# A change to a kernel

A Trainium2 kernel in Tile. Each change is traced through the code before it is run; then its result is given, and at the end why.

## The inputs

From the reference program:

~~~python
kernel_name = 'mk_adj_resnorm_d2_adj_512_afa544'
def setup_inputs(seed: int = 0):
    np.random.seed(seed)
    _w = jnp.asarray
    def _rec_inputs():
        import jax
        import jax.numpy as jnp
        _gk = jax.random.key(seed)
        x = -0.0002928 + 1 * jax.random.normal(jax.random.fold_in(_gk, 1), (64, 256, 512), jnp.float32)
        _a = jax.random.bernoulli(jax.random.fold_in(_gk, 2), 0.125, (256, 256))
        _af = _a.astype(jnp.float32)
        adj = _af
        return x, adj
    x, adj = _rec_inputs()
    def _L0_gnn_setup():
        import jax, jax.numpy as jnp
        import numpy as np
        B, N, D, H = (4, 2048, 512, 8)
        HD = D // H
        key = jax.random.key(seed)
        ks = jax.random.split(key, 10)
        x = jax.random.normal(ks[0], (B, N, D), dtype=jnp.float32)
        adj = (jax.random.uniform(ks[1], (N, N)) < 0.1).astype(jnp.float32)
        s = 1.0 / np.sqrt(D)
        Wq = jax.random.normal(ks[2], (D, D), dtype=jnp.float32) * s
        Wk = jax.random.normal(ks[3], (D, D), dtype=jnp.float32) * s
        Wv = jax.random.normal(ks[4], (D, D), dtype=jnp.float32) * s
        Wo = jax.random.normal(ks[5], (D, D), dtype=jnp.float32) * s
        bq = jnp.zeros((D,), jnp.float32)
        bk = jnp.zeros((D,), jnp.float32)
        bv = jnp.zeros((D,), jnp.float32)
        bo = jnp.zeros((D,), jnp.float32)
        return {'x': x, 'adj': adj, 'Wq': Wq, 'bq': bq, 'Wk': Wk, 'bk': bk, 'Wv': Wv, 'bv': bv, 'Wo': Wo, 'bo': bo}
    _L0_gnn_all = _L0_gnn_setup()
    _L0_gnn_in = {k: v for k, v in _L0_gnn_all.items() if k in ('Wq', 'bq', 'Wk', 'bk', 'Wv', 'bv', 'Wo', 'bo', )}
    del _L0_gnn_all
    def _L1_gnn_setup():
        import jax, jax.numpy as jnp
        import numpy as np
        B, N, D, O = (8, 4096, 512, 512)
        key = jax.random.key(seed)
        k1, k2, k3, k4 = jax.random.split(key, 4)
        x = jax.random.normal(k1, (B, N, D), dtype=jnp.float32)
        adj = jax.random.uniform(k2, (N, N), dtype=jnp.float32)
        weight = jax.random.normal(k3, (D, O), dtype=jnp.float32) * 0.02
        bias = jax.random.normal(k4, (O,), dtype=jnp.float32) * 0.02
        return {'x': x, 'adj': adj, 'weight': weight, 'bias': bias}
    _L1_gnn_all = _L1_gnn_setup()
    _L1_gnn_in = {k: v for k, v in _L1_gnn_all.items() if k in ('weight', 'bias', )}
    del _L1_gnn_all
    return {
        "x": x,
        "adj": adj,
        "L0_gnn_Wq": _L0_gnn_in["Wq"],
        "L0_gnn_bq": _L0_gnn_in["bq"],
        "L0_gnn_Wk": _L0_gnn_in["Wk"],
        "L0_gnn_bk": _L0_gnn_in["bk"],
        "L0_gnn_Wv": _L0_gnn_in["Wv"],
        "L0_gnn_bv": _L0_gnn_in["bv"],
        "L0_gnn_Wo": _L0_gnn_in["Wo"],
        "L0_gnn_bo": _L0_gnn_in["bo"],
        "L1_gnn_weight": _L1_gnn_in["weight"],
        "L1_gnn_bias": _L1_gnn_in["bias"],
    }
~~~

## The kernel

This version passes the check below.

~~~python
import math
from contextlib import ExitStack
import concourse.bass as bass
import concourse.tile as tile
from concourse import mybir
from concourse.masks import make_identity
F32 = mybir.dt.float32
F32R = mybir.dt.float32r
I32 = mybir.dt.int32
AF = mybir.ActivationFunctionType
OP = mybir.AluOpType
AX = mybir.AxisListType
P = 128
H = 8
EPS = 1e-5
FINE = 4096.0
RHO = 4095 / 4096
CUT = 4096 / 4095 * (1 - 2.0 ** -13)
MASKED = -1000000000.0
RANGE = 1e15
def tile_adj_resnorm(tc, x, adj, wq, bq, wk, bk, wv, bv, wo, bo, w1, b1, out):
    good = fast(tc, x, adj, wq, bq, wk, bk, wv, bv, wo, bo, w1, b1, out)
    with tc.If(good < P):
        general(tc, x, adj, wq, bq, wk, bk, wv, bv, wo, bo, w1, b1, out)
def fast(tc, x, adj, wq, bq, wk, bk, wv, bv, wo, bo, w1, b1, out):
    nc = tc.nc
    B, N, D = x.shape
    HD = D // H
    DC = D // P
    NC = N // P
    NP = B // 2
    HF = D // 2
    assert B % 2 == 0 and B > 4 and D == 512 and N == 256 and HD == 64
    qscale = 1.0 / math.sqrt(HD)
    xc = x.rearrange("(t b) (c p) d -> t b c p d", b=2, p=P)
    xb = x.rearrange("(t b) (m i) (d q j) -> t d q i (b m) j", b=2, i=32, d=DC, q=4)
    xr = x.rearrange("(t b) (c p) d -> t p b c d", b=2, p=P)
    outr = out.rearrange("(t b) (c p) d -> t b p c d", b=2, p=P)
    ctx = ExitStack()
    pool = lambda name, bufs, **kw: ctx.enter_context(tc.tile_pool(name=name, bufs=bufs, **kw))
    cpool = pool("consts", 1)
    one = pool("one", 1)
    two = pool("two", 2)
    four = pool("four", 4)
    wring = pool("wr", 6)
    scratch = pool("scratch", 1, space=bass.MemoryType.DRAM)
    small = pool("small", 2)
    ps_at = pool("ps_at", 5, space=bass.MemoryType.PSUM)
    ps_mm = pool("ps_mm", 3, space=bass.MemoryType.PSUM)
    XC, XF, XP, R, Q, K, V, E, SM, O, SET, HL, ST, LN = ({} for _ in range(14))
    RAW, SCRATCH, W = {}, {}, {}
    def load_x(p, i):
        if p < NP:
            t = XC[p, i] = four.tile([P, D], F32, name="x")
            for q in range(4):
                nc.sync.dma_start(t[q * 32:(q + 1) * 32].rearrange("i (m j) -> i m j", j=32), xb[p, i, q])
    def load_r(p):
        if p < NP:
            t = two.tile([P, 2, NC, D], F32, name="r")
            nc.sync.dma_start(t, xr[p])
            R[p] = [t[:, b] for b in range(2)]
    def by_partition(b, name):
        t = cpool.tile([P, DC], F32, name=name)
        nc.sync.dma_start(t, b.rearrange("(c p) -> p c", p=P))
        return t
    def on_all(b, name):
        t = cpool.tile([P, D], F32, name=name)
        nc.sync.dma_start(t, b.partition_broadcast(P))
        return t
    STAGES = [("v", 0), ("qk1", 0), ("qk0", 1)]
    for p in range(1, NP):
        STAGES += [("v", p), ("qk1", p), ("o", p - 1), *([("qk0", p + 1)] if p + 1 < NP else []), ("l", p - 1)]
    STAGES += [("o", NP - 1), ("l", NP - 1)]
    ended = [0]
    def ring(name):
        return [wring.tile([P, 2, 2, D], F32R, name="wr") for _ in range(3)]
    def load_w(stage):
        name, p = stage
        if stage not in W and not (p == NP - 1 and name in "ol"):
            W[stage] = ring(name)
            for i in range(3):
                nc.gpsimd.dma_start(W[stage][i], SCRATCH[name, i])
    def end_stage():
        ended[0] += 1
        if ended[0] + 1 < len(STAGES) and ended[0] > 1:
            load_w(STAGES[ended[0] + 1])
    def split(raw, parts):
        high, low, diff = parts
        nc.scalar.activation(high, raw, AF.Copy, scale=CUT)
        nc.vector.scalar_tensor_tensor(low, high.bitcast(F32), -RHO, raw, op0=OP.mult, op1=OP.add)
        nc.vector.scalar_tensor_tensor(diff, high.bitcast(F32), -1 / FINE, low.bitcast(F32), op0=OP.mult, op1=OP.add)
        nc.scalar.activation(low, low.bitcast(F32), AF.Copy, scale=FINE / RHO)
    def keep(name, i, k, part):
        if (name, i) not in SCRATCH:
            SCRATCH[name, i] = scratch.tile([P, 2, 2, D], F32, name=f"{name}{i}")
        to = SCRATCH[name, i] if k is None else SCRATCH[name, i][:, k // 2, k % 2]
        nc.sync.dma_start(to, part.bitcast(F32))
    def split_in_ring(stage, k):
        name, p = stage
        if k == 0:
            W[stage] = ring(name)
        t = [w[:, k // 2, k % 2] for w in W[stage]]
        if name == "v":
            split(RAW["v", k], t)
        else:
            g, which = int(name[2]), "qk"[k // 2]
            raw = RAW[which][:, 2 * (k % 2):2 * (k % 2) + 2, g * HF:(g + 1) * HF]
            split(raw, [u.rearrange("p (k e) -> p k e", k=2) for u in t])
        if k == DC - 1:
            for i in range(3):
                keep(name, i, None, W[stage][i])
    def split_aside(name, k):
        t = [four.tile([P, D], F32R, name="sh") for _ in range(3)]
        split(RAW[name, k], t)
        for i in range(3):
            keep(name, i, k, t[i])
    ones = cpool.tile([P, 32], F32, name="ones")
    nc.gpsimd.memset(ones, 1.0)
    rows0 = []
    for i in range(4):
        t = four.tile([P, D], F32, name="o")
        nc.sync.dma_start(t, xc[0, i // 2, i % 2])
        rows0.append(t)
    for which, w in (("q", wq), ("k", wk)):
        RAW[which] = two.tile([P, DC, D], F32, name="r")
        nc.scalar.dma_start(RAW[which][:, :, 0:HF], w.rearrange("(c p) e -> p c e", p=P)[:, :, 0:HF])
    ident = one.tile([P, P], F32, name="z")
    make_identity(nc, ident)
    nc.scalar.activation(small.tile([P, 1], F32, name="table"), ones[:, 0:1], AF.Exp)
    bq_s, bk_s = by_partition(bq, "bq"), by_partition(bk, "bk")
    for k in range(DC):
        RAW["v", k] = four.tile([P, D], F32, name="sh")
        nc.sync.dma_start(RAW["v", k], wv[k * P:(k + 1) * P])
    for which, w in (("q", wq), ("k", wk)):
        nc.scalar.dma_start(RAW[which][:, :, HF:], w.rearrange("(c p) e -> p c e", p=P)[:, :, HF:])
    adj_s = two.tile([P, NC, N], F32, name="vc")
    nc.sync.dma_start(adj_s, adj.rearrange("(c p) m -> p c m", p=P))
    for i in range(4):
        load_x(1, i)
    for k in range(DC):
        RAW["o", k] = four.tile([P, D], F32, name="sl")
        nc.sync.dma_start(RAW["o", k], wo[k // 2 * HF:(k // 2 + 1) * HF].rearrange("(h a i) e -> a h i e", h=4, a=2)[k % 2])
    bv_s = cpool.tile([P, DC], F32, name="bv")
    for d in range(DC):
        nc.sync.dma_start(bv_s[:, d:d + 1], bv.rearrange("(g h a i u) -> g a h i u", h=4, a=2, i=32, u=1)[d // 2, d % 2])
    bo_s, b1_s = on_all(bo, "bo"), on_all(b1, "b1")
    for k in range(DC):
        RAW["l", k] = four.tile([P, D], F32, name="sd")
        nc.sync.dma_start(RAW["l", k], w1[k * P:(k + 1) * P])
    power = cpool.tile([P, 2], F32, name="power")
    nc.gpsimd.memset(power, -0.5)
    adjT = cpool.tile([P, NC, N], F32R, name="adjT")
    mask = adjT.bitcast(F32)
    acc = cpool.tile([P, 2, N // 32], F32, name="acc")
    def adj_t():
        pt = ps_mm.tile([P, NC, N], F32, name="mm")
        for mc in range(NC):
            for c in range(NC):
                nc.tensor.transpose(pt[:, mc, c * P:(c + 1) * P], adj_s[:, c, mc * P:(mc + 1) * P], ident)
        nc.vector.tensor_copy(adjT, pt)
        square = two.tile([P, NC, N], F32, name="vc")
        nc.vector.tensor_tensor(square, adj_s, adj_s, op=OP.mult)
        nc.vector.tensor_tensor(square, square, adj_s, op=OP.not_equal)
        nc.vector.memset(acc, 0.0)
        nc.vector.tensor_reduce(acc[:, 0, 0:1], square, AX.XY, OP.max)
        nc.vector.tensor_scalar(acc, acc, RANGE * RANGE, None, op0=OP.mult)
    def bv_wo():
        wide = one.tile([P, DC, P], F32, name="z")
        nc.vector.tensor_copy(wide, bv_s[:, :, None].to_broadcast([P, DC, P]))
        pm = ps_mm.tile([P, D], F32, name="mm")
        for d in range(DC):
            nc.tensor.matmul(pm, wide[:, d, :], RAW["o", d], start=d == 0, stop=d == DC - 1)
        nc.vector.tensor_tensor(bo_s, bo_s, pm, op=OP.add)
    def x_first(i):
        if i == 0:
            for d in range(DC):
                if d % 2 == 0:
                    t = one.tile([P, 2, D], F32, name=f"e{2 + d // 2}")
                XF[0, d] = t[:, d % 2]
        pt = ps_mm.tile([P, DC, P], F32, name="mm")
        for d in range(DC):
            nc.tensor.transpose(pt[:, d, :], rows0[i][:, d * P:(d + 1) * P], ident)
        for d in range(DC):
            to = XF[0, d][:, i * P:(i + 1) * P]
            if d % 2:
                nc.scalar.activation(to, pt[:, d], AF.Copy)
            else:
                nc.vector.tensor_copy(to, pt[:, d])
    def x_t(p, k):
        if p < NP:
            XF[p, k] = two.tile([P, D], F32, name="xT")
            nc.vector.transpose(XF[p, k], XC.pop((p, k)))
            load_x(p + 1, k)
    def x_high(p, k):
        if p < NP:
            XP[p, k] = [four.tile([P, D], F32R, name=n) for n in ("high", "low", "diff")]
            nc.scalar.activation(XP[p, k][0], XF[p, k], AF.Copy, scale=CUT)
    def rest(parts, a):
        high, low, diff = parts
        nc.vector.scalar_tensor_tensor(low, high.bitcast(F32), -RHO, a, op0=OP.mult, op1=OP.add)
        nc.vector.scalar_tensor_tensor(diff, low.bitcast(F32), -FINE, high.bitcast(F32), op0=OP.mult, op1=OP.add)
    def x_rest(p, k):
        if p < NP:
            rest(XP[p, k], XF.pop((p, k)) if p else XF[p, k])
    def set_high(name, p, b, half, a):
        free = p == NP - 1 and (name, half) != ("o", 0) and (name, b) != ("l", 1)
        names = ("high", "low", "diff") if free else ("sh", "sl", "sd")
        t = SET[name, p, b, half] = [four.tile([P, 2, N], F32R, name=n) for n in names]
        nc.scalar.activation(t[0], a, AF.Copy, scale=CUT)
    def o_high(p, b, g):
        if 0 <= p < NP:
            set_high("o", p, b, g, O[p, b, g])
    def o_rest(p, b, g):
        if 0 <= p < NP:
            rest(SET["o", p, b, g], O.pop((p, b, g)))
    def operands(name, p, j, k):
        cols = slice(j * P, (j + 1) * P)
        if name == "v":
            pairs = [(XP[p, k][i][:, cols], W["v", p][i][:, k // 2, k % 2]) for i in range(3)]
        elif name in "qk":
            g, c = divmod(j, 2)
            if p == 0 and g == 0:
                return [(RAW[name][:, k, cols], XF[p, k])]
            e = slice(c * P, (c + 1) * P)
            w = [t[:, "qk".index(name)].rearrange("p s (k e) -> p (s k) e", k=2)[:, k, e] for t in W[f"qk{g}", p]]
            pairs = [(w[i], XP[p, k][i]) for i in range(3)]
        else:
            b, c = divmod(j, 2)
            t = SET[name, p, b, k // 2]
            pairs = [(t[i][:, k % 2, c * P:(c + 1) * P], W[name, min(p, NP - 2)][i][:, k // 2, k % 2]) for i in range(3)]
        return [pairs[i] for i in (1, 0, 2)]
    def product(name, p, j):
        pm = ps_mm.tile([P, D], F32, name="mm")
        pairs = [operands(name, p, j, k) for k in range(DC)]
        n = len(pairs[0])
        for i in range(n):
            for k in range(DC):
                nc.tensor.matmul(pm, *pairs[k][i], start=i == 0 and k == 0, stop=i == n - 1 and k == DC - 1)
        scale = RHO if n == 3 else 1.0
        b, c = divmod(j, 2)
        if name in "ol":
            r = R[p][b][:, c]
            if c == 0:
                ST[p, name, b] = two.tile([P, 2], F32, name="sums")
            nc.vector.scalar_tensor_tensor(r, pm, scale, r, op0=OP.mult, op1=OP.add, accum_out=ST[p, name, b][:, c:c + 1])
        elif name == "v":
            if c == 0:
                V[p, b] = two.tile([P, NC, D], F32, name="v")
            nc.scalar.activation(V[p, b][:, c], pm, AF.Copy, scale=scale)
        else:
            T, bias = (K, bk_s) if name == "k" else (Q, bq_s)
            if c == 0:
                T[p, b] = two.tile([P, 2, 2, N], F32, name=name + "T")
            nc.scalar.activation(T[p, b][:, c].rearrange("p b i -> p (b i)"), pm, AF.Identity, bias=bias[:, j:j + 1], scale=scale)
    def values(p, g, between=()):
        if not 0 <= p < NP:
            for f, *args in between:
                f(*args)
            return
        at = ps_at.tile([P, 2, N], F32, name="at")
        for b in range(2):
            sm = SM.pop((p, g, b))
            for h in range(4):
                nc.tensor.matmul(at[h * 32:(h + 1) * 32, b, :], ones, sm[:, h % 2, h // 2, :], start=True, stop=True)
        zc = one.tile([P, 2, N], F32, name="zc")
        nc.scalar.activation(zc, at, AF.Copy)
        for f, *args in between:
            f(*args)
        vc = []
        for b in range(2):
            at = ps_at.tile([P, 2, N], F32, name="at")
            for a in range(2):
                for kc in range(NC):
                    for h in range(4):
                        col = g * HF + h * HD + a * 32
                        nc.tensor.matmul(at[h * 32:(h + 1) * 32, a, :], V[p, b][:, kc, col:col + 32],
                                         E[p, g, b, kc][:, h % 2, h // 2, :], start=kc == 0, stop=kc == NC - 1)
            vc.append(two.tile([P, 2, N], F32, name="vc"))
            nc.scalar.activation(vc[b], at, AF.Copy)
        n = 2 * N // 32
        z = one.tile([P, 2 * N], F32, name="z")
        nc.vector.transpose(z, zc.rearrange("p b n -> p (b n)"))
        z1 = z.rearrange("p (j k) -> p j k", k=32)[:, :, 0]
        rz = small.tile([P, n], F32, name="rz")
        nc.vector.reciprocal(rz, z1)
        rs = one.tile([P, 2, N], F32, name="zc")
        nc.vector.transpose(rs.rearrange("p b n -> p (b n)"), rz[:, :, None].to_broadcast([P, n, 32]))
        seen = small.tile([P, n], F32, name="seen")
        nc.gpsimd.tensor_tensor(seen, rz, z1, op=OP.add)
        total = acc.rearrange("p b j -> p (b j)")
        nc.gpsimd.tensor_tensor(total, total, seen, op=OP.add)
        for b in range(2):
            O[p, b, g] = four.tile([P, 2, N], F32, name="o")
            nc.vector.tensor_tensor(O[p, b, g], vc[b], rs[:, b, None].to_broadcast([P, 2, N]), op=OP.mult)
    def scores(p, g):
        if not 0 <= p < NP:
            return
        for b in range(2):
            for kc in range(NC):
                sc = [ps_at.tile([P, 2, N], F32, name="at") for s in range(2)]
                for a in range(2):
                    for s in range(2):
                        r = slice(s * HD, (s + 1) * HD)
                        nc.tensor.matmul(sc[s][:, a, :], K[p, g][r, a, b, kc * P:(kc + 1) * P], Q[p, g][r, a, b, :],
                                         start=True, stop=True)
                e = E[p, g, b, kc] = one.tile([P, 2, 2, N], F32, name=f"e{2 * b + kc}")
                for s in range(2):
                    nc.scalar.activation(e[:, s], sc[s], AF.Exp, scale=qscale)
    def masked(p, g, b, kc):
        if 0 <= p < NP:
            e = E[p, g, b, kc].rearrange("p s a n -> p (s a) n")
            nc.vector.tensor_tensor(e, e, mask[:, kc:kc + 1, :].to_broadcast([P, 4, N]), op=OP.mult)
    def summed(p, g, b):
        if 0 <= p < NP:
            sm = SM[p, g, b] = two.tile([P, 2, 2, N], F32, name="sm")
            nc.vector.tensor_tensor(sm, E[p, g, b, 0], E[p, g, b, 1], op=OP.add)
    def masks(p, g, b):
        return [(masked, p, g, b, 0), (masked, p, g, b, 1), (summed, p, g, b)]
    def biased(p, b, bias):
        if 0 <= p < NP:
            nc.vector.tensor_tensor(R[p][b], R[p][b], bias[:, None, :].to_broadcast([P, NC, D]), op=OP.add)
    def with_bo(p, b):
        biased(p, b, bo_s)
    def with_b1(p, b):
        biased(p, b, b1_s)
    def mean(p, name, b):
        if 0 <= p < NP:
            t = LN[p, name, b] = [small.tile([P, 2], F32, name=n) for n in ("mean", "squares", "rstd", "less")]
            nc.vector.tensor_scalar(t[0], ST.pop((p, name, b)), -1 / D, None, op0=OP.mult)
    def squared(p, name, j):
        if 0 <= p < NP:
            b, c = divmod(j, 2)
            t = LN[p, name, b]
            waste = one.tile([P, D], mybir.dt.bfloat16, name="waste")
            nc.scalar.activation(waste, R[p][b][:, c], AF.Square, bias=t[0][:, c:c + 1], accum_out=t[1][:, c:c + 1])
    def inverse(p, name, b):
        if 0 <= p < NP:
            t = LN[p, name, b]
            nc.vector.tensor_scalar(t[1], t[1], 1 / D, EPS, op0=OP.mult, op1=OP.add)
            nc.gpsimd.tensor_tensor(t[2], t[1], power, op=OP.pow)
    def less(p, name, b):
        if 0 <= p < NP:
            t = LN[p, name, b]
            nc.vector.tensor_tensor(t[3], t[0], t[2], op=OP.mult)
    def normed(p, name, j):
        if 0 <= p < NP:
            b, c = divmod(j, 2)
            t, r = LN[p, name, b], R[p][b][:, c]
            nc.scalar.activation(r, r, AF.Identity, scale=t[2][:, c:c + 1], bias=t[3][:, c:c + 1])
            if name == "l":
                if p == NP - 1:
                    nc.sync.dma_start(outr[p, b, :, c], r)
                elif c:
                    nc.sync.dma_start(outr[p, b], R[p][b])
                if j == 3:
                    load_r(p + 2)
    def hl_high(p, b, half):
        if 0 <= p < NP:
            t = HL[p, b, half] = two.tile([P, 2, NC, HF], F32R, name="hl")
            nc.scalar.activation(t[:, 0], R[p][b][:, :, half * HF:(half + 1) * HF], AF.Copy)
    def hl_low(p, b, half):
        if 0 <= p < NP:
            t = HL[p, b, half]
            nc.vector.tensor_tensor(t[:, 1], R[p][b][:, :, half * HF:(half + 1) * HF], t[:, 0].bitcast(F32), op=OP.subtract)
    def adj_x(p, b, half):
        if 0 <= p < NP:
            t = HL.pop((p, b, half))
            pm = ps_mm.tile([P, 2, N], F32, name="mm")
            for j in range(2):
                for mc in range(NC):
                    for i in range(2):
                        nc.tensor.matmul(pm[:, j, :], t[:, i, mc, j * P:(j + 1) * P], adjT[:, mc, :],
                                         start=mc == 0 and i == 0, stop=mc == NC - 1 and i == 1)
            set_high("l", p, b, half, pm)
            rest(SET["l", p, b, half], pm)
    def do(*tasks):
        for t in tasks:
            for f, *args in (t if isinstance(t, list) else [t]):
                f(*args)
    def block(name, p, j):
        if 0 <= p < NP:
            product(name, p, j)
    def stage_end(p):
        if 0 <= p < NP:
            end_stage()
    def first(w):
        q, n = w - 1, w + 1
        values(q, 1, [(squared, q - 1, "l", 2), (squared, q - 1, "l", 3)])
        scores(w, 0)
        do((inverse, q - 1, "l", 1), masks(w, 0, 0),
           (o_high, q, 0, 1), (o_high, q, 1, 1), (block, "v", w, 0), (o_rest, q, 0, 1), (o_rest, q, 1, 1),
           (less, q - 1, "l", 1), masks(w, 0, 1),
           (block, "v", w, 1), (normed, q - 1, "l", 2), (normed, q - 1, "l", 3),
           (with_bo, q, 0), (with_bo, q, 1),
           (block, "v", w, 2), (x_t, n, 0), (block, "v", w, 3), (x_t, n, 1), (stage_end, w),
           (block, "q", w, 2), (block, "k", w, 2), (block, "q", w, 3), (block, "k", w, 3), (stage_end, w),
           (x_high, n, 0), (x_high, n, 1),
           (block, "o", q, 0), (x_rest, n, 0), (x_t, n, 2), (x_high, n, 2),
           (block, "o", q, 1), (mean, q, "o", 0), (squared, q, "o", 0), (squared, q, "o", 1),
           (x_rest, n, 1), (x_t, n, 3), (inverse, q, "o", 0), (x_high, n, 3),
           (block, "o", q, 2), (x_rest, n, 2), (less, q, "o", 0), (normed, q, "o", 0), (normed, q, "o", 1),
           (block, "o", q, 3), (mean, q, "o", 1), (x_rest, n, 3), (hl_high, q, 0, 0), (hl_high, q, 0, 1), (stage_end, q))
    def second(w):
        q, n = w - 1, w + 1
        values(w, 0, [(squared, q, "o", 2), (squared, q, "o", 3), (hl_low, q, 0, 0), (hl_low, q, 0, 1)])
        scores(w, 1)
        do((inverse, q, "o", 1), (with_b1, q, 0),
           (block, "q", n, 0), (less, q, "o", 1), (normed, q, "o", 2), (normed, q, "o", 3),
           (adj_x, q, 0, 0), masks(w, 1, 0),
           (block, "k", n, 0), (hl_high, q, 1, 0), (hl_high, q, 1, 1), (hl_low, q, 1, 0), (hl_low, q, 1, 1),
           (adj_x, q, 0, 1), masks(w, 1, 1)[:1],
           (block, "q", n, 1), (with_b1, q, 1),
           (adj_x, q, 1, 0), (block, "k", n, 1), (stage_end, n), (adj_x, q, 1, 1), masks(w, 1, 1)[1:],
           (block, "l", q, 0), (block, "l", q, 1), (mean, q, "l", 0), (squared, q, "l", 0), (squared, q, "l", 1),
           (o_high, w, 0, 0), (inverse, q, "l", 0), (o_rest, w, 0, 0),
           (block, "l", q, 2), (less, q, "l", 0), (normed, q, "l", 0), (normed, q, "l", 1),
           (block, "l", q, 3), (mean, q, "l", 1), (o_high, w, 1, 0), (o_rest, w, 1, 0), (stage_end, q))
    def start():
        do(*((x_first, i) for i in range(4)))
        do((block, "q", 0, 0), (split_in_ring, ("v", 0), 0), (block, "k", 0, 0), (split_in_ring, ("v", 0), 1),
           (x_high, 0, 0), (x_high, 0, 1), (x_rest, 0, 0), (x_rest, 0, 1),
           (block, "q", 0, 1), (split_in_ring, ("v", 0), 2), (block, "k", 0, 1), (split_in_ring, ("v", 0), 3),
           (x_high, 0, 2), (x_high, 0, 3), (x_rest, 0, 2), (x_rest, 0, 3), (adj_t,))
        scores(0, 0)
        qk = lambda g, p: [(split_in_ring, (f"qk{g}", p), k) for k in range(4)]
        o, l = ([(split_aside, n, k) for k in range(4)] for n in "ol")
        do((block, "v", 0, 0), qk(1, 0)[:2], (block, "v", 0, 1), qk(1, 0)[2:], masks(0, 0, 0),
           (block, "v", 0, 2), (block, "v", 0, 3), (stage_end, 0), masks(0, 0, 1), qk(0, 1)[:2], (x_t, 1, 0), (x_t, 1, 1),
           (block, "q", 0, 2), (block, "k", 0, 2), qk(0, 1)[2:], (block, "q", 0, 3), (block, "k", 0, 3), (stage_end, 0),
           (x_high, 1, 0), (x_high, 1, 1), (x_rest, 1, 0), (x_rest, 1, 1), (x_t, 1, 2), (x_t, 1, 3),
           (x_high, 1, 2), (x_high, 1, 3), (x_rest, 1, 2), (x_rest, 1, 3))
        values(0, 0)
        scores(0, 1)
        do((bv_wo,), (block, "q", 1, 0), masks(0, 1, 0), o[:2], (block, "k", 1, 0), o[2:], masks(0, 1, 1),
           (block, "q", 1, 1), l[:2], (load_r, 0), (load_r, 1), (block, "k", 1, 1), (stage_end, 0), l[2:],
           (o_high, 0, 0, 0), (o_rest, 0, 0, 0), (o_high, 0, 1, 0), (o_rest, 0, 1, 0))
    def last():
        p, q = NP - 1, NP - 2
        values(p, 0, [(squared, q, "o", 2), (squared, q, "o", 3), (hl_low, q, 0, 0), (hl_low, q, 0, 1)])
        scores(p, 1)
        do((inverse, q, "o", 1), (with_b1, q, 0), (less, q, "o", 1),
           (normed, q, "o", 2), (normed, q, "o", 3), (adj_x, q, 0, 0), (adj_x, q, 0, 1),
           masks(p, 1, 0), (hl_high, q, 1, 0), (hl_high, q, 1, 1), (hl_low, q, 1, 0), (hl_low, q, 1, 1), (with_b1, q, 1),
           (block, "l", q, 0), masks(p, 1, 1), (block, "l", q, 1),
           (adj_x, q, 1, 0), (adj_x, q, 1, 1),
           (mean, q, "l", 0), (squared, q, "l", 0), (squared, q, "l", 1), (inverse, q, "l", 0),
           (o_high, p, 0, 0), (o_rest, p, 0, 0), (o_high, p, 1, 0), (o_rest, p, 1, 0))
        values(p, 1)
        do((less, q, "l", 0), (o_high, p, 0, 1), (o_rest, p, 0, 1), (o_high, p, 1, 1), (o_rest, p, 1, 1),
           (block, "l", q, 2), (normed, q, "l", 0), (normed, q, "l", 1), (with_bo, p, 0),
           (block, "o", p, 0), (with_bo, p, 1), (block, "o", p, 1), (mean, p, "o", 0), (squared, p, "o", 0), (squared, p, "o", 1),
           (inverse, p, "o", 0), (less, p, "o", 0), (normed, p, "o", 0), (normed, p, "o", 1),
           (block, "o", p, 2), (hl_high, p, 0, 0), (hl_high, p, 0, 1), (hl_low, p, 0, 0), (hl_low, p, 0, 1),
           (block, "o", p, 3), (mean, p, "o", 1), (squared, p, "o", 2), (squared, p, "o", 3), (inverse, p, "o", 1), (less, p, "o", 1),
           (normed, p, "o", 2), (normed, p, "o", 3),
           (block, "l", q, 3), (mean, q, "l", 1), (adj_x, p, 0, 0), (adj_x, p, 0, 1),
           (hl_high, p, 1, 0), (hl_high, p, 1, 1), (hl_low, p, 1, 0), (hl_low, p, 1, 1), (with_b1, p, 0), (with_b1, p, 1),
           (squared, q, "l", 2), (squared, q, "l", 3), (inverse, q, "l", 1), (less, q, "l", 1),
           (block, "l", p, 0), (adj_x, p, 1, 0), (adj_x, p, 1, 1), (block, "l", p, 1),
           (normed, q, "l", 2), (normed, q, "l", 3),
           (mean, p, "l", 0), (squared, p, "l", 0), (squared, p, "l", 1), (inverse, p, "l", 0), (less, p, "l", 0),
           (block, "l", p, 2), (normed, p, "l", 0), (normed, p, "l", 1), (block, "l", p, 3), (mean, p, "l", 1),
           (squared, p, "l", 2), (squared, p, "l", 3), (inverse, p, "l", 1), (less, p, "l", 1),
           (normed, p, "l", 2), (normed, p, "l", 3))
    PE, DVE, ACT = mybir.EngineType.PE, mybir.EngineType.DVE, mybir.EngineType.Activation
    with tc.manual_schedule(engines={PE}):
        start()
    with tc.manual_schedule(engines={PE, DVE, ACT}):
        for w in range(1, NP):
            first(w)
            if w < NP - 1:
                second(w)
    with tc.manual_schedule(engines={PE}):
        last()
    good = one.tile([P, 2, N // 32], F32, name="z")
    nc.vector.tensor_scalar(good, acc, RANGE, None, op0=OP.is_le)
    least = small.tile([P, 1], F32, name="table")
    nc.vector.tensor_reduce(least, good, AX.XY, OP.min)
    count = ps_mm.tile([P, 1], F32, name="mm")
    nc.tensor.matmul(count[0:32], ones, least, start=True, stop=True)
    n_good = small.tile([1, 1], mybir.dt.int32, name="n_good")
    nc.vector.tensor_copy(n_good, count[0:1])
    got = nc.values_load(n_good[0:1, 0:1], min_val=0, max_val=P,
                         skip_runtime_bounds_check_because="it counts partitions")
    ctx.close()
    return got
def general(tc, x, adj, wq, bq, wk, bk, wv, bv, wo, bo, w1, b1, out):
    nc = tc.nc
    B, N, D = x.shape
    DC, NC, G, HG = D // P, N // P, 2, H // 2
    xr = x.rearrange("b (c p) d -> b p c d", p=P)
    outr = out.rearrange("b (c p) d -> b p c d", p=P)
    with ExitStack() as ctx:
        cpool = ctx.enter_context(tc.tile_pool(name="g_consts", bufs=1))
        work = ctx.enter_context(tc.tile_pool(name="g_work", bufs=1))
        small = ctx.enter_context(tc.tile_pool(name="g_small", bufs=2))
        ps_sc = ctx.enter_context(tc.tile_pool(name="g_sc", bufs=1, space=bass.MemoryType.PSUM))
        ps_mm = ctx.enter_context(tc.tile_pool(name="g_mm", bufs=2, space=bass.MemoryType.PSUM))
        ident = cpool.tile([P, P], F32, name="g_ident")
        make_identity(nc, ident)
        def weights(w, name):
            t = cpool.tile([P, DC, D], F32, name=name)
            nc.sync.dma_start(t, w.rearrange("(c p) e -> p c e", p=P))
            return t
        def on_all(b, name):
            t = cpool.tile([P, D], F32, name=name)
            nc.sync.dma_start(t, b.partition_broadcast(P))
            return t
        def by_partition(b, name):
            t = cpool.tile([P, DC], F32, name=name)
            nc.sync.dma_start(t, b.rearrange("(c p) -> p c", p=P))
            return t
        wq_s, wk_s, wv_s = weights(wq, "g_wq"), weights(wk, "g_wk"), weights(wv, "g_wv")
        wo_s, w1_s = weights(wo, "g_wo"), weights(w1, "g_w1")
        bq_s, bk_s = by_partition(bq, "g_bq"), by_partition(bk, "g_bk")
        bv_s, bo_s, b1_s = on_all(bv, "g_bv"), on_all(bo, "g_bo"), on_all(b1, "g_b1")
        adj_s = cpool.tile([P, NC, N], F32, name="g_adj")
        nc.sync.dma_start(adj_s, adj.rearrange("(c p) m -> p c m", p=P))
        mask = cpool.tile([P, NC, N], F32, name="g_mask")
        nc.vector.tensor_scalar(mask, adj_s, -1.0, 1.0, op0=OP.mult, op1=OP.add)
        nc.vector.tensor_scalar(mask, mask, MASKED, None, op0=OP.mult)
        adjT = cpool.tile([P, NC, N], F32, name="g_adjT")
        pt = ps_mm.tile([P, NC, N], F32, name="g_mm")
        for mc in range(NC):
            for c in range(NC):
                nc.tensor.transpose(pt[:, mc, c * P:(c + 1) * P], adj_s[:, c, mc * P:(mc + 1) * P], ident)
        nc.vector.tensor_copy(adjT, pt)
        power = cpool.tile([P, 1], F32, name="g_power")
        nc.gpsimd.memset(power, -0.5)
        def flipped(to, rows, c):
            pt = ps_mm.tile([P, DC, P], F32, name="g_mm")
            for d in range(DC):
                nc.tensor.transpose(pt[:, d, :], rows[:, c, d * P:(d + 1) * P], ident)
            nc.vector.tensor_copy(to[:, :, c * P:(c + 1) * P], pt)
        def product(left, right, n):
            pm = ps_mm.tile([P, n], F32, name="g_mm")
            for d in range(DC):
                nc.tensor.matmul(pm, left(d), right(d), start=d == 0, stop=d == DC - 1)
            return pm
        def layer_norm(y, res, pm):
            nc.vector.tensor_tensor(y, pm, res, op=OP.add)
            st = small.tile([P, nc.vector.BN_STATS_DIM], F32, name="g_st")
            nc.vector.bn_stats(st, y)
            mv = small.tile([P, nc.vector.BN_AGGR_DIM], F32, name="g_mv")
            nc.vector.bn_aggr(mv, st)
            ve = small.tile([P, 1], F32, name="g_ve")
            nc.vector.tensor_scalar(ve, mv[:, 1:2], EPS, None, op0=OP.add)
            rstd = small.tile([P, 1], F32, name="g_rstd")
            nc.gpsimd.tensor_tensor(rstd, ve, power, op=OP.pow)
            nc.vector.tensor_scalar(y, y, mv[:, 0:1], rstd, op0=OP.subtract, op1=OP.mult)
        with tc.For_i(0, B, 1) as i:
            X = work.tile([P, NC, D], F32, name="g_x")
            nc.sync.dma_start(X, xr[bass.ds(i, 1)].rearrange("o p c d -> p (o c) d"))
            XT = work.tile([P, DC, N], F32, name="g_xT")
            for c in range(NC):
                flipped(XT, X, c)
            QT = work.tile([P, DC, N], F32, name="g_qT")
            KT = work.tile([P, DC, N], F32, name="g_kT")
            for w, b, to in ((wq_s, bq_s, QT), (wk_s, bk_s, KT)):
                for c in range(DC):
                    pm = product(lambda d: w[:, d, c * P:(c + 1) * P], lambda d: XT[:, d, :], N)
                    nc.vector.tensor_scalar(to[:, c, :], pm, b[:, c:c + 1], None, op0=OP.add)
            nc.vector.tensor_scalar(QT, QT, 1.0 / math.sqrt(D // H), None, op0=OP.mult)
            V = work.tile([P, NC, D], F32, name="g_v")
            for c in range(NC):
                pm = product(lambda d: XT[:, d, c * P:(c + 1) * P], lambda d: wv_s[:, d, :], D)
                nc.vector.tensor_tensor(V[:, c, :], pm, bv_s, op=OP.add)
                nc.vector.tensor_tensor(X[:, c, :], X[:, c, :], bo_s, op=OP.add)
            O = work.tile([P, NC, D], F32, name="g_o")
            for c in range(NC):
                for g in range(G):
                    sc = ps_sc.tile([P, 2, HG // 2, N], F32, name="g_sc")
                    for a in range(HG // 2):
                        for s in range(2):
                            r = slice(s * 64, (s + 1) * 64)
                            nc.tensor.matmul(sc[:, s, a, :], QT[r, g * 2 + a, c * P:(c + 1) * P],
                                             KT[r, g * 2 + a, :], start=True, stop=True)
                    e = work.tile([P, HG, N], F32, name="g_e")
                    nc.vector.tensor_tensor(e, sc.rearrange("p s a n -> p (s a) n"),
                                            mask[:, c:c + 1, :].to_broadcast([P, HG, N]), op=OP.add)
                    top = small.tile([P, HG], F32, name="g_top")
                    nc.vector.tensor_reduce(top, e, AX.X, OP.max, negate=True)
                    total = small.tile([P, HG], F32, name="g_total")
                    for j in range(HG):
                        nc.scalar.activation(e[:, j, :], e[:, j, :], AF.Exp, bias=top[:, j:j + 1],
                                             accum_out=total[:, j:j + 1])
                    rs = small.tile([P, HG], F32, name="g_rs")
                    nc.vector.reciprocal(rs, total)
                    eT = work.tile([P, NC, HG, P], F32, name="g_eT")
                    for kc in range(NC):
                        pt = ps_mm.tile([P, HG, P], F32, name="g_mm")
                        for j in range(HG):
                            nc.tensor.transpose(pt[:, j, :], e[:, j, kc * P:(kc + 1) * P], ident)
                        nc.vector.tensor_copy(eT[:, kc], pt)
                    pv = ps_mm.tile([P, HG, 64], F32, name="g_mm")
                    for j in range(HG):
                        h = g * HG + 2 * (j % 2) + j // 2
                        for kc in range(NC):
                            nc.tensor.matmul(pv[:, j, :], eT[:, kc, j, :], V[:, kc, h * 64:(h + 1) * 64],
                                             start=kc == 0, stop=kc == NC - 1)
                    for j in range(HG):
                        h = g * HG + 2 * (j % 2) + j // 2
                        nc.vector.tensor_scalar(O[:, c, h * 64:(h + 1) * 64], pv[:, j, :], rs[:, j:j + 1], None,
                                                op0=OP.mult)
            for c in range(NC):
                flipped(XT, O, c)
            for c in range(NC):
                pm = product(lambda d: XT[:, d, c * P:(c + 1) * P], lambda d: wo_s[:, d, :], D)
                layer_norm(X[:, c, :], X[:, c, :], pm)
            for d in range(DC):
                pm = ps_mm.tile([P, N], F32, name="g_mm")
                for mc in range(NC):
                    nc.tensor.matmul(pm, X[:, mc, d * P:(d + 1) * P], adjT[:, mc, :], start=mc == 0,
                                     stop=mc == NC - 1)
                nc.vector.tensor_copy(QT[:, d, :], pm)
            for c in range(NC):
                nc.vector.tensor_tensor(X[:, c, :], X[:, c, :], b1_s, op=OP.add)
                pm = product(lambda d: QT[:, d, c * P:(c + 1) * P], lambda d: w1_s[:, d, :], D)
                layer_norm(V[:, c, :], X[:, c, :], pm)
            nc.sync.dma_start(outr[bass.ds(i, 1)].rearrange("o p c d -> p (o c) d"), V)
_INS = ['x', 'adj', 'L0_gnn_Wq', 'L0_gnn_bq', 'L0_gnn_Wk', 'L0_gnn_bk', 'L0_gnn_Wv', 'L0_gnn_bv',
        'L0_gnn_Wo', 'L0_gnn_bo', 'L1_gnn_weight', 'L1_gnn_bias']
_OUTS = [((64, 256, 512), 'float32')]
def kernel(**inputs):
    import numpy as _np
    import concourse.bacc as _bacc
    import concourse.tile as _tile
    from concourse import mybir as _mybir
    from concourse.bass_utils import run_bass_kernel_spmd as _run
    nc = _bacc.Bacc("TRN2", target_bir_lowering=False, num_devices=1)
    arrays, args = {}, []
    for name in _INS:
        a = _np.ascontiguousarray(inputs[name])
        arrays[f"in_{name}_dram"] = a
        args.append(nc.dram_tensor(f"in_{name}_dram", a.shape, _mybir.dt.from_np(a.dtype), kind="ExternalInput").ap())
    for i, (shape, dtype) in enumerate(_OUTS):
        dt = _mybir.dt.from_np(_np.dtype(dtype))
        args.append(nc.dram_tensor(f"out_{i}_dram", shape, dt, kind="ExternalOutput").ap())
    with _tile.TileContext(nc) as tc:
        tile_adj_resnorm(tc, *args)
    r = _run(nc, [arrays], core_ids=[0])
    got = tuple(r.results[0][f"out_{i}_dram"] for i in range(len(_OUTS)))
    return got[0]
~~~

## The check

Each version is built for the chip and then run in the instruction-level simulator with its race detector on. The run must end, and the outputs must be finite and agree with the reference within bounds. A version can fail by a data race, a semaphore race, a deadlock, NaN or inf, wrong values, a read of memory that it has not written, or a refusal by the build. The simulator fills memory that was never written with NaN and refuses most reads of bytes that still belong to an earlier tile. Tile gives a tile its slot at its first write; tiles of one tag take their slots in the order in which the code first writes them, while other ready work may be reordered; a deadlock over slots is found when the kernel is built. The race detector takes semaphore waits and drains, with what follows from them, as order. Queue order serves between TensorE's matmuls and transposes, except in the row-tile case below; on another engine it does not order a compute instruction's write after an earlier compute instruction's read, whatever the distance. It also counts as data races, when nothing orders them, two engines on one PSUM bank and 32-partition quadrant, reads included; two matmuls from different row tiles of one tiling mode into one bank and quadrant; and two Pool instructions in which different Q7 cores both read or both write the same 16 partitions, the cores being counted from each operand's start partition. A wait on an engine's compute instruction covers its earlier compute instructions. Most reads of SBUF or PSUM bytes last written under another tensor's name are refused, padding included.

## Change 1, to the kernel above

~~~diff
--- before.py
+++ after.py
@@ -48,7 +48,7 @@
     ps_at = pool("ps_at", 5, space=bass.MemoryType.PSUM)
     ps_mm = pool("ps_mm", 3, space=bass.MemoryType.PSUM)
     XC, XF, XP, R, Q, K, V, E, SM, O, SET, HL, ST, LN = ({} for _ in range(14))
-    RAW, SCRATCH, W = {}, {}, {}
+    RAW, SCRATCH, W, ASIDE, SPARE = {}, {}, {}, {}, []
     def load_x(p, i):
         if p < NP:
             t = XC[p, i] = four.tile([P, D], F32, name="x")
@@ -56,7 +56,7 @@
                 nc.sync.dma_start(t[q * 32:(q + 1) * 32].rearrange("i (m j) -> i m j", j=32), xb[p, i, q])
     def load_r(p):
         if p < NP:
-            t = two.tile([P, 2, NC, D], F32, name="r")
+            t = SPARE.pop() if SPARE else two.tile([P, 2, NC, D], F32, name="r")
             nc.sync.dma_start(t, xr[p])
             R[p] = [t[:, b] for b in range(2)]
     def by_partition(b, name):
@@ -84,9 +84,10 @@
         ended[0] += 1
         if ended[0] + 1 < len(STAGES) and ended[0] > 1:
             load_w(STAGES[ended[0] + 1])
-    def split(raw, parts):
+    def split_high(raw, parts):
+        nc.scalar.activation(parts[0], raw, AF.Copy, scale=CUT)
+    def split_rest(raw, parts):
         high, low, diff = parts
-        nc.scalar.activation(high, raw, AF.Copy, scale=CUT)
         nc.vector.scalar_tensor_tensor(low, high.bitcast(F32), -RHO, raw, op0=OP.mult, op1=OP.add)
         nc.vector.scalar_tensor_tensor(diff, high.bitcast(F32), -1 / FINE, low.bitcast(F32), op0=OP.mult, op1=OP.add)
         nc.scalar.activation(low, low.bitcast(F32), AF.Copy, scale=FINE / RHO)
@@ -95,23 +96,37 @@
             SCRATCH[name, i] = scratch.tile([P, 2, 2, D], F32, name=f"{name}{i}")
         to = SCRATCH[name, i] if k is None else SCRATCH[name, i][:, k // 2, k % 2]
         nc.sync.dma_start(to, part.bitcast(F32))
-    def split_in_ring(stage, k):
-        name, p = stage
-        if k == 0:
+    def in_ring(f, name, p, k):
+        stage = name, p
+        if stage not in W:
             W[stage] = ring(name)
         t = [w[:, k // 2, k % 2] for w in W[stage]]
         if name == "v":
-            split(RAW["v", k], t)
+            f(RAW["v", k], t)
         else:
             g, which = int(name[2]), "qk"[k // 2]
             raw = RAW[which][:, 2 * (k % 2):2 * (k % 2) + 2, g * HF:(g + 1) * HF]
-            split(raw, [u.rearrange("p (k e) -> p k e", k=2) for u in t])
-        if k == DC - 1:
+            f(raw, [u.rearrange("p (k e) -> p k e", k=2) for u in t])
+        if f is split_rest and k == DC - 1:
             for i in range(3):
                 keep(name, i, None, W[stage][i])
-    def split_aside(name, k):
-        t = [four.tile([P, D], F32R, name="sh") for _ in range(3)]
-        split(RAW[name, k], t)
+    def ring_high(name, p, k):
+        in_ring(split_high, name, p, k)
+    def ring_rest(name, p, k):
+        in_ring(split_rest, name, p, k)
+    def aside_high(name, k):
+        if name == "o":
+            t = [four.tile([P, D], F32R, name=("sh", "sd")[(3 * k + i) % 2]) for i in range(3)]
+        else:
+            if k == 0:
+                SPARE.append(two.tile([P, 2, NC, D], F32, name="r"))
+            slots = [(3 * k + i) % 4 for i in range(3)]
+            t = [SPARE[0].bitcast(F32R)[:, u // 2, u % 2] for u in slots]
+        ASIDE[name, k] = t
+        split_high(RAW[name, k], t)
+    def aside_rest(name, k):
+        t = ASIDE.pop((name, k))
+        split_rest(RAW[name, k], t)
         for i in range(3):
             keep(name, i, k, t[i])
     ones = cpool.tile([P, 32], F32, name="ones")
@@ -145,7 +160,9 @@
         nc.sync.dma_start(bv_s[:, d:d + 1], bv.rearrange("(g h a i u) -> g a h i u", h=4, a=2, i=32, u=1)[d // 2, d % 2])
     bo_s, b1_s = on_all(bo, "bo"), on_all(b1, "b1")
     for k in range(DC):
-        RAW["l", k] = four.tile([P, D], F32, name="sd")
+        if k % 2 == 0:
+            raw_l = two.tile([P, 2, D], F32, name="hl")
+        RAW["l", k] = raw_l[:, k % 2]
         nc.sync.dma_start(RAW["l", k], w1[k * P:(k + 1) * P])
     power = cpool.tile([P, 2], F32, name="power")
     nc.gpsimd.memset(power, -0.5)
@@ -158,6 +175,7 @@
             for c in range(NC):
                 nc.tensor.transpose(pt[:, mc, c * P:(c + 1) * P], adj_s[:, c, mc * P:(mc + 1) * P], ident)
         nc.vector.tensor_copy(adjT, pt)
+    def square_adj():
         square = two.tile([P, NC, N], F32, name="vc")
         nc.vector.tensor_tensor(square, adj_s, adj_s, op=OP.mult)
         nc.vector.tensor_tensor(square, square, adj_s, op=OP.not_equal)
@@ -383,17 +401,18 @@
     def stage_end(p):
         if 0 <= p < NP:
             end_stage()
-    def first(w):
+    def first(w, rest=([], []), more=[[]] * 6):
         q, n = w - 1, w + 1
         values(q, 1, [(squared, q - 1, "l", 2), (squared, q - 1, "l", 3)])
         scores(w, 0)
-        do((inverse, q - 1, "l", 1), masks(w, 0, 0),
+        do((inverse, q - 1, "l", 1), masks(w, 0, 0), *rest,
            (o_high, q, 0, 1), (o_high, q, 1, 1), (block, "v", w, 0), (o_rest, q, 0, 1), (o_rest, q, 1, 1),
            (less, q - 1, "l", 1), masks(w, 0, 1),
            (block, "v", w, 1), (normed, q - 1, "l", 2), (normed, q - 1, "l", 3),
            (with_bo, q, 0), (with_bo, q, 1),
-           (block, "v", w, 2), (x_t, n, 0), (block, "v", w, 3), (x_t, n, 1), (stage_end, w),
-           (block, "q", w, 2), (block, "k", w, 2), (block, "q", w, 3), (block, "k", w, 3), (stage_end, w),
+           (block, "v", w, 2), (x_t, n, 0), (block, "v", w, 3), more[0], (x_t, n, 1), (stage_end, w),
+           (block, "q", w, 2), more[1], (block, "k", w, 2), more[2], (block, "q", w, 3), more[3],
+           (block, "k", w, 3), more[4], (stage_end, w),
            (x_high, n, 0), (x_high, n, 1),
            (block, "o", q, 0), (x_rest, n, 0), (x_t, n, 2), (x_high, n, 2),
            (block, "o", q, 1), (mean, q, "o", 0), (squared, q, "o", 0), (squared, q, "o", 1),
@@ -406,8 +425,8 @@
         scores(w, 1)
         do((inverse, q, "o", 1), (with_b1, q, 0),
            (block, "q", n, 0), (less, q, "o", 1), (normed, q, "o", 2), (normed, q, "o", 3),
-           (adj_x, q, 0, 0), masks(w, 1, 0),
-           (block, "k", n, 0), (hl_high, q, 1, 0), (hl_high, q, 1, 1), (hl_low, q, 1, 0), (hl_low, q, 1, 1),
+           (hl_high, q, 1, 0), (hl_high, q, 1, 1), (hl_low, q, 1, 0), (hl_low, q, 1, 1), (adj_x, q, 0, 0),
+           (block, "k", n, 0), masks(w, 1, 0),
            (adj_x, q, 0, 1), masks(w, 1, 1)[:1],
            (block, "q", n, 1), (with_b1, q, 1),
            (adj_x, q, 1, 0), (block, "k", n, 1), (stage_end, n), (adj_x, q, 1, 1), masks(w, 1, 1)[1:],
@@ -415,25 +434,26 @@
            (o_high, w, 0, 0), (inverse, q, "l", 0), (o_rest, w, 0, 0),
            (block, "l", q, 2), (less, q, "l", 0), (normed, q, "l", 0), (normed, q, "l", 1),
            (block, "l", q, 3), (mean, q, "l", 1), (o_high, w, 1, 0), (o_rest, w, 1, 0), (stage_end, q))
+    def pairs_of(high, rest, *args):
+        h, r = ([(f, *args, k) for k in range(4)] for f in (high, rest))
+        return h[:2], r[:1] + h[2:3] + r[1:2] + h[3:], r[2:]
     def start():
-        do(*((x_first, i) for i in range(4)))
-        do((block, "q", 0, 0), (split_in_ring, ("v", 0), 0), (block, "k", 0, 0), (split_in_ring, ("v", 0), 1),
-           (x_high, 0, 0), (x_high, 0, 1), (x_rest, 0, 0), (x_rest, 0, 1),
-           (block, "q", 0, 1), (split_in_ring, ("v", 0), 2), (block, "k", 0, 1), (split_in_ring, ("v", 0), 3),
-           (x_high, 0, 2), (x_high, 0, 3), (x_rest, 0, 2), (x_rest, 0, 3), (adj_t,))
+        do(*((x_first, i) for i in range(4)), *((x_high, 0, i) for i in range(4)))
+        v, qk1, qk0 = (pairs_of(ring_high, ring_rest, *stage) for stage in STAGES[:3])
+        o = pairs_of(aside_high, aside_rest, "o")
+        do((block, "q", 0, 0), (x_rest, 0, 0), (x_rest, 0, 1), v[0], (block, "k", 0, 0), (x_rest, 0, 2), v[1],
+           (block, "q", 0, 1), (x_rest, 0, 3), v[2], (block, "k", 0, 1), (adj_t,))
         scores(0, 0)
-        qk = lambda g, p: [(split_in_ring, (f"qk{g}", p), k) for k in range(4)]
-        o, l = ([(split_aside, n, k) for k in range(4)] for n in "ol")
-        do((block, "v", 0, 0), qk(1, 0)[:2], (block, "v", 0, 1), qk(1, 0)[2:], masks(0, 0, 0),
-           (block, "v", 0, 2), (block, "v", 0, 3), (stage_end, 0), masks(0, 0, 1), qk(0, 1)[:2], (x_t, 1, 0), (x_t, 1, 1),
-           (block, "q", 0, 2), (block, "k", 0, 2), qk(0, 1)[2:], (block, "q", 0, 3), (block, "k", 0, 3), (stage_end, 0),
-           (x_high, 1, 0), (x_high, 1, 1), (x_rest, 1, 0), (x_rest, 1, 1), (x_t, 1, 2), (x_t, 1, 3),
-           (x_high, 1, 2), (x_high, 1, 3), (x_rest, 1, 2), (x_rest, 1, 3))
-        values(0, 0)
+        do(masks(0, 0, 0), (block, "v", 0, 0), qk1[0], (block, "v", 0, 1), qk1[1], (block, "v", 0, 2), qk1[2],
+           (block, "v", 0, 3), (stage_end, 0), masks(0, 0, 1),
+           (block, "q", 0, 2), qk0[0], (block, "k", 0, 2), qk0[1], (x_t, 1, 0), (x_t, 1, 1),
+           (block, "q", 0, 3), qk0[2], (x_high, 1, 0), (x_high, 1, 1), (block, "k", 0, 3), (stage_end, 0),
+           (x_rest, 1, 0), (x_rest, 1, 1), (load_r, 0))
+        values(0, 0, [(x_t, 1, 2), (x_t, 1, 3), (x_high, 1, 2), (x_high, 1, 3)])
         scores(0, 1)
-        do((bv_wo,), (block, "q", 1, 0), masks(0, 1, 0), o[:2], (block, "k", 1, 0), o[2:], masks(0, 1, 1),
-           (block, "q", 1, 1), l[:2], (load_r, 0), (load_r, 1), (block, "k", 1, 1), (stage_end, 0), l[2:],
-           (o_high, 0, 0, 0), (o_rest, 0, 0, 0), (o_high, 0, 1, 0), (o_rest, 0, 1, 0))
+        do((bv_wo,), (x_rest, 1, 2), (x_rest, 1, 3), (block, "q", 1, 0), masks(0, 1, 0), (block, "k", 1, 0), masks(0, 1, 1),
+           (block, "q", 1, 1), o[0], (square_adj,), (block, "k", 1, 1), (stage_end, 0), o[1])
+        return o[2], [(f, 0, b, 0) for b in range(2) for f in (o_high, o_rest)]
     def last():
         p, q = NP - 1, NP - 2
         values(p, 0, [(squared, q, "o", 2), (squared, q, "o", 3), (hl_low, q, 0, 0), (hl_low, q, 0, 1)])
@@ -463,10 +483,13 @@
            (squared, p, "l", 2), (squared, p, "l", 3), (inverse, p, "l", 1), (less, p, "l", 1),
            (normed, p, "l", 2), (normed, p, "l", 3))
     PE, DVE, ACT = mybir.EngineType.PE, mybir.EngineType.DVE, mybir.EngineType.Activation
-    with tc.manual_schedule(engines={PE}):
-        start()
     with tc.manual_schedule(engines={PE, DVE, ACT}):
-        for w in range(1, NP):
+        left = start()
+        h, r = ([(f, "l", k) for k in range(DC)] for f in (aside_high, aside_rest))
+        first(1, left, (h[:1], r[:1] + h[1:2], r[1:2], h[2:3], r[2:3] + h[3:], []))
+        do(r[3:], (load_r, 1))
+        second(1)
+        for w in range(2, NP):
             first(w)
             if w < NP - 1:
                 second(w)
~~~

### Trace

1. The diff, in order.
- `load_r` takes a tile from `SPARE` if there is one, else allocates tag `r` (2 slots).
- `split` becomes `split_high` (ACT) and `split_rest` (two DVE operations, one ACT).
- `split_in_ring` becomes `ring_high`/`ring_rest` on tag `wr`. `split_aside` becomes `aside_high`/`aside_rest`: "o" uses tags `sh` and `sd`, "l" uses quarters of one `r` tile in `SPARE`.
- `RAW["l", k]` moves from `sd` to halves of two `hl` tiles.
- `adj_t` is cut in two; its second half becomes `square_adj`.
- `first` gains `rest` and `more`; `second` swaps `masks` with `hl_high`/`hl_low`.
- `start` is reordered, with `square_adj` late, and returns the remaining "o" work.
- The driver puts PE, DVE and ACT in manual order from the start, splits "l" inside `first(1)`, and runs `do(r[3:], (load_r, 1))` after it.

2. Tag `r`. First writes in order: RAW q, RAW k, `load_r(0)`, the `SPARE` tile. RAW q and k are last read by `qk0[2]`, which stands before `(load_r, 0)`. `SPARE` is created in `aside_high("l", 0)` inside `first(1)`, after `load_r(0)`, so `load_r(0)` finds the list empty. `load_r(1)` pops it after `r[3]`. The quarters for k=0..3 are {0,1,2}, {3,0,1}, {2,3,0}, {1,2,3}. `high` of k=1 goes to 3, `high` of k=2 to 2, and each reuse is a tracked write after read on one tile. Two live tiles at a time fit two slots.

3. Tag `hl`. [P,2,D] F32 is 4096 bytes per partition, and so is [P,2,NC,HF]. RAW l 0,1 and RAW l 2,3 hold the two slots. At the end of `first(1)`, `(hl_high, q, 0, 1)` on ACT needs the second slot, which `r[3]` reads on DVE. Can that close a cycle? `r[3]`'s DVE operations need only `h[3]`'s high part, written earlier on ACT in `more[4]`, and DVE has nothing between them waiting on that `hl_high`. ACT waits and DVE proceeds.

4. Tag `vc` (2 slots). Formerly `adj_s` was dead before `values(0, 0)`; now `square_adj`, which reads it, stands after. First writes: `adj_s`, vc[0], vc[1], square. vc[1] must wait until vc[0] is free. Its reader is `nc.vector.tensor_tensor(O[p, b, g], vc[b], ...)` with b=0, whose inputs are vc[0] and `rs`. `rs` comes from zc through z and rz, none of which needs vc[1]. So DVE reaches that multiply while ACT waits, and the slot frees without a cycle. `square` then takes a freed slot.

5. The other thing moved with `square_adj`. After the diff its body is the `square` lines followed by the unchanged `nc.vector.memset(acc, 0.0)`, `tensor_reduce(acc[:, 0, 0:1], square, ...)` and the scaling of `acc`. Who writes `acc` before its first read? Its allocation, `acc = cpool.tile([P, 2, N // 32], F32, name="acc")`, writes nothing, and no other memset names it; `power` has its own.
Order in `start`: `do(..., (adj_t,))`, `scores(0, 0)`, a `do`, `values(0, 0, ...)`, `scores(0, 1)`, then the `do` holding `(square_adj,)`.
`values(0, 0)` runs, as p=0 lies in range, and issues `nc.gpsimd.tensor_tensor(total, total, seen, op=OP.add)` where `total = acc.rearrange("p b j -> p (b j)")`. That is the first instruction to touch `acc`, and it reads all 16 columns. Dependencies follow code order, so the later memset becomes a write after this read and cannot be moved in front of it. The add therefore reads 128 × 16 words never written, filled with NaN.

6. Does the later memset undo it? It overwrites `acc` with zero, so the final count need not be NaN, but the sum from p=0, g=0 is lost and the unwritten read has already happened. Nothing between clears it.

7. The "l" weights in scratch. `STAGES` begins v0, qk1 0, qk0 1, v1, qk1 1, o0, qk0 2, l0. `ended` is 1, 2, 3 over `start`, then 4 and 5 in `first(1)`, and 6 at its final `(stage_end, q)`. At 6, `load_w(STAGES[7])` is `("l", 0)`, and `nc.gpsimd.dma_start(W[stage][i], SCRATCH[name, i])` reads the whole [P,2,2,D]. `SCRATCH["l", i]` exists from k=0, so there is no KeyError. But `more` holds only `r[0]`, `r[1]` and `r[2]`; `r[3]`, which writes `[:, 1, 1]`, stands in `do(r[3:], ...)` after `first(1)`. That quarter of each of three scratch tensors is read before any write. This is a second fault of the same kind, feeding every "l" product of pair 0.

8. The "o" weights, by contrast: `o[2]` is returned in `left` and run through `*rest` before `(block, "v", w, 0)`. `load_w(("o", 0))` is called at `ended` = 4, after that, so all four parts are written.

9. `x_high(1, 0)` now stands ahead of `(block, "k", 0, 3)` on ACT and needs a `high` slot that this product frees. PE needs an `mm` slot, and the ACT evacuations of the preceding products are issued earlier, so PE gets through. `xT` slots for k=2,3 follow `x_rest(1, 0)` and `x_rest(1, 1)`, as required.

10. Weighing. No slot cycle was found, and the operands keep legal engines and types. Two reads of unwritten memory are certain on every schedule: `acc` in `values(0, 0)`, met first, and the last quarter of the "l" scratch. A NaN on the way is the same event seen later, since the cause is reading bytes nobody wrote. The forecast is a failure by a read of never-written memory at the Pool add into `acc`.

Verdict before the run: it reads memory that it has not written, or goes out of bounds (chance of passing: 3 in 100).

### Result

The version read memory that it had not written, or went out of bounds.

~~~text
RuntimeError: Attempt to read data for sbuf tensor acc_164 (id: 37) accessed memory that's uninitialized
~~~

## Trying a fix

Step 5 names this fault: `acc_164` is `acc`, read by the Pool add in `values(0, 0)` before its memset. A repair needs the memset early, while the late flag must add to running sums, neither clearing nor scaling them. Step 7's `("l", 3)` ordering fault is mended too.

~~~diff
--- before.py
+++ after.py
@@ -176,11 +176,12 @@
                 nc.tensor.transpose(pt[:, mc, c * P:(c + 1) * P], adj_s[:, c, mc * P:(mc + 1) * P], ident)
         nc.vector.tensor_copy(adjT, pt)
+        nc.vector.memset(acc, 0.0)
     def square_adj():
         square = two.tile([P, NC, N], F32, name="vc")
         nc.vector.tensor_tensor(square, adj_s, adj_s, op=OP.mult)
         nc.vector.tensor_tensor(square, square, adj_s, op=OP.not_equal)
-        nc.vector.memset(acc, 0.0)
-        nc.vector.tensor_reduce(acc[:, 0, 0:1], square, AX.XY, OP.max)
-        nc.vector.tensor_scalar(acc, acc, RANGE * RANGE, None, op0=OP.mult)
+        flag = small.tile([P, 1], F32, name="table")
+        nc.vector.tensor_reduce(flag, square, AX.XY, OP.max)
+        nc.vector.scalar_tensor_tensor(acc[:, 0, 0:1], flag, RANGE * RANGE, acc[:, 0, 0:1], op0=OP.mult, op1=OP.add)
     def bv_wo():
         wide = one.tile([P, DC, P], F32, name="z")
@@ -419,5 +420,6 @@
            (x_rest, n, 1), (x_t, n, 3), (inverse, q, "o", 0), (x_high, n, 3),
            (block, "o", q, 2), (x_rest, n, 2), (less, q, "o", 0), (normed, q, "o", 0), (normed, q, "o", 1),
-           (block, "o", q, 3), (mean, q, "o", 1), (x_rest, n, 3), (hl_high, q, 0, 0), (hl_high, q, 0, 1), (stage_end, q))
+           (block, "o", q, 3), (mean, q, "o", 1), (x_rest, n, 3), (hl_high, q, 0, 0), (hl_high, q, 0, 1),
+           more[5], (stage_end, q))
     def second(w):
         q, n = w - 1, w + 1
@@ -487,6 +489,6 @@
         left = start()
         h, r = ([(f, "l", k) for k in range(DC)] for f in (aside_high, aside_rest))
-        first(1, left, (h[:1], r[:1] + h[1:2], r[1:2], h[2:3], r[2:3] + h[3:], []))
-        do(r[3:], (load_r, 1))
+        first(1, left, (h[:1], r[:1] + h[1:2], r[1:2], h[2:3], r[2:3] + h[3:], r[3:]))
+        do((load_r, 1))
         second(1)
         for w in range(2, NP):
~~~

The memset now precedes every read of `acc`, and the late flag keeps the sums already there. The fourth "l" part reaches scratch before `load_w(("l", 0))`, while the PE, DVE and ACT tasks of that stage keep their order. The flag shares tag `table`, so no space is added. The remaining risk is a hidden fault in the many moved tasks; the build had already found no slot deadlock. Chance of passing: 86 in 100.

The patched version passed the check.

The run confirms that the three mending hunks together pass; the patched version was not run on a chip. The patch cures both faults. The `acc` hunk keeps `square_adj` late and gives up only the late place of the memset, which could also stand right after the allocation of `acc`. The two `more[5]` hunks make `load_w` wait for the fourth "l" part, as the data requires. No run tested either mend alone, so neither is proven singly.

## Why change 1 failed

The rule that decides is the check's refusal of a read of never-written memory, and dependencies follow code order, so a later memset cannot serve an earlier add. In the kernel before the change the memset stood inside `adj_t`, ahead of `scores(0, 0)` and of every sum.

By the code a chip is harmed too: the late memset discards the range evidence of pair 0, group 0, so the choice of `general` can be missed. For the check's inputs this part alone likely changes no output (not run).

The trace in hindsight. Step 5 decided it, naming the tensor and the Pool add. Step 2 is false in "RAW q and k are last read by `qk0[2]`": `"qk"[k // 2]` gives q for k=0 and 1, so RAW q is last read in `qk0[1]`; RAW k is right, and the conclusion holds. Step 3's "need only `h[3]`'s high part" is too narrow: `r[3]` writes its low and diff into quarters 2 and 3, so it also waits for the `keep` DMAs that read the high and low of k=2 there. Those follow from `r[2]`, which stands earlier in `more[4]`, so the conclusion holds.

Step 7's second fault follows from the code, but the failing run stopped at `acc`, so no run showed it. The patched version lacks it: `r[3:]` stands in `more[5]`, before the `(stage_end, q)` that sets `ended` to 6. The failing version was stopped by a read in execution, so its build found no slot cycle, as steps 3, 4 and 9 concluded.

To carry over. When a helper is split and its second half moved later, list every tensor that half initialises and find the first reader of each in the new order. If the moved half also scales or overwrites a running sum, moving the memset alone is not enough. Do the same for scratch written in parts and reloaded whole.
